# A change to a kernel

A Trainium2 kernel in Tile. Each change is traced through the code before it is run; then its result is given, and at the end why.

## The inputs

From the reference program:

~~~python
kernel_name = 'mk_adj_resnorm_d2_adj_768_a76b01'
~~~

The reference program's inputs, by name, type and shape:

~~~text
x: float32 [128, 64, 768]
adj: bool [128, 64, 64]
L0_gnn_W: float32 [12, 768, 64]
L0_gnn_b: float32 [64]
L0_gnn_w_src: float32 [12, 64, 1]
L0_gnn_w_dst: float32 [12, 64, 1]
L0_gnn_H_w: float32 [768, 768]
L0_gnn_H_b: float32 [768]
L1_gnn_Wq: float32 [768, 768]
L1_gnn_bq: float32 [768]
L1_gnn_Wk: float32 [768, 768]
L1_gnn_bk: float32 [768]
L1_gnn_Wv: float32 [768, 768]
L1_gnn_bv: float32 [768]
L1_gnn_Wf: float32 [768, 768]
L1_gnn_bf: float32 [768]
~~~

## The kernel

This version passes the check below.

~~~python
import math
from contextlib import ExitStack
import concourse.bass as bass
import concourse.tile as tile
from concourse import mybir
from concourse._compat import with_exitstack
from concourse.masks import make_identity
F32 = mybir.dt.float32
U8 = mybir.dt.uint8
AF = mybir.ActivationFunctionType
ALU = mybir.AluOpType
AX = mybir.AxisListType
PSUM = bass.MemoryType.PSUM
DRAM = bass.MemoryType.DRAM
P = 128
N = 64
D = 768
KC = D // P
KH = KC // 2
HALF = D // 2
H0, E0 = 12, 64
H1, E1 = 6, 128
BANK = 512
EP = E0 + 2
LEAKY = 0.2
EPS = 1e-5
NEG = -float(2**60)
X11, X12, X21, X22, S1, S2, S3, S4 = range(8)
W11, W21, W22, T1, T2, T3, N4 = range(7)
TURNS = (
    ("P1", 0, X11, W11),
    ("P6", 1, S2, T2),
    ("P2", 0, X12, W21),
    ("P7", 1, S3, T3),
    ("P5", 2, S1, T1),
    ("P4", 1, X22, N4),
    ("P3", 2, S4, W22),
)
class Beat:
    def __init__(self):
        self.lines = []
        self.soon = []
        self.due = None
    def start(self, line, after=0):
        self.lines.append([after, line])
    def product(self, emit, then):
        emit()
        self.tick()
        self.due = then
    def tick(self):
        due, self.due = self.due, None
        soon, self.soon = self.soon, []
        if due:
            due()
        for work in soon:
            work()
        for line in list(self.lines):
            if line[0] > 0:
                line[0] -= 1
                continue
            wait = next(line[1], None)
            if wait is None:
                self.lines.remove(line)
            else:
                line[0] = wait - 1
    def until(self, there):
        while not there():
            self.tick()
    def drain(self):
        while self.due or self.soon or self.lines:
            self.tick()
@with_exitstack
def two_layers(
    ctx: ExitStack,
    tc: tile.TileContext,
    x: bass.AP,
    xT: bass.AP,
    adj: bass.AP,
    w0: bass.AP,
    b0: bass.AP,
    w_src: bass.AP,
    w_dst: bass.AP,
    h_w: bass.AP,
    h_b: bass.AP,
    wq: bass.AP,
    bq: bass.AP,
    wk: bass.AP,
    bk: bass.AP,
    wv: bass.AP,
    bv: bass.AP,
    wf: bass.AP,
    bf: bass.AP,
    out: bass.AP,
):
    nc = tc.nc
    n_tiles = x.shape[0] // P
    n_quads = n_tiles // 4
    n_pairs = n_tiles // 2
    beat = Beat()
    const = ctx.enter_context(tc.tile_pool(name="const", bufs=1))
    wpool = ctx.enter_context(tc.tile_pool(name="weights", bufs=3))
    dram = ctx.enter_context(tc.tile_pool(name="dram", bufs=1, space=DRAM))
    dense = ctx.enter_context(tc.tile_pool(name="dense", bufs=4, space=PSUM))
    tiny = ctx.enter_context(tc.tile_pool(name="tiny", bufs=3))
    def sb(pool, shape, tag, name, bufs=None, dtype=F32):
        return pool.tile(shape, dtype, tag=tag, name=name, bufs=bufs)
    ident = const.tile([P, P], F32, name="ident")
    make_identity(nc, ident)
    power = const.tile([P, 1], F32, name="power")
    nc.vector.memset(power, -0.5)
    three = const.tile([P, 1], F32, name="three")
    nc.vector.memset(three, 3.0)
    bv_sb = const.tile([P, KC], F32, name="bv_sb")
    bq_sb = const.tile([P, H1], F32, name="bq_sb")
    bk_sb = const.tile([P, H1], F32, name="bk_sb")
    def prepared(w, name, queue, engine):
        t = sb(wpool, [P, 7, KH, HALF], "w", name)
        blocks = w.rearrange("(k c p) (m n) -> k m p c n", k=2, p=P, m=2)
        for at, k, m in ((W11, 0, 0), (W21, 1, 0), (W22, 1, 1), (T3, 0, 1)):
            queue.dma_start(t[:, at], blocks[k, m])
        yield t
        engine.tensor_tensor(t[:, T1], t[:, T3], t[:, W11], ALU.subtract)
        yield
        engine.tensor_tensor(t[:, T2], t[:, W22], t[:, T1], ALU.subtract)
        yield
        engine.tensor_tensor(t[:, T3], t[:, W22], t[:, T3], ALU.subtract)
        engine.tensor_tensor(t[:, N4], t[:, W21], t[:, T2], ALU.subtract)
    def at_once(steps):
        t = next(steps)
        for _ in steps:
            pass
        return t
    def heads(ap, n):
        return ap.rearrange("p (h e) -> p h e", h=n)
    def over_heads(ap, n):
        return ap.unsqueeze(1).to_broadcast([P, n, ap.shape[1]])
    def per_head(ap, k):
        return ap.unsqueeze(2).to_broadcast([P, ap.shape[1], k])
    def row(w, name, pool):
        t = pool.tile([P, w.shape[0]], F32, name=name)
        nc.sync.dma_start(t, w.partition_broadcast(P))
        return t
    def sums_of_tokens(engine, s, b11, b12, b21, b22):
        engine.tensor_tensor(s[:, 0], b21, b22, ALU.add)
        engine.tensor_tensor(s[:, 1], s[:, 0], b11, ALU.subtract)
        yield 1
        engine.tensor_tensor(s[:, 2], b11, b21, ALU.subtract)
        engine.tensor_tensor(s[:, 3], b12, s[:, 1], ALU.subtract)
    def by_token(name, blocks, w, reads):
        sums = [sb(dense, [P, BANK], "dense", f"{name}{i}") for i in range(3)]
        begun = set()
        for what, to, xb, wb in TURNS:
            ps = sums[to][:, 0:HALF]
            def emit():
                for c in range(KH):
                    nc.tensor.matmul(
                        ps,
                        lhsT=blocks[xb][:, c, :],
                        rhs=w[:, wb, c, :],
                        start=(c == 0 and to not in begun),
                        stop=(c == KH - 1),
                        skip_group_check=True,
                    )
            read = reads[what]
            beat.product(emit, lambda read=read, ps=ps: read(ps))
            begun.add(to)
    def variance_to_scale(y, eps, name):
        stats = tiny.tile([P, 2, nc.vector.BN_STATS_DIM], F32, tag="stats", name=f"st_{name}")
        for i in range(2):
            nc.vector.bn_stats(stats[:, i, :], y[:, i * HALF : (i + 1) * HALF])
        mv = tiny.tile([P, nc.vector.BN_AGGR_DIM], F32, tag="mv", name=f"mv_{name}")
        nc.vector.bn_aggr(mv, stats.rearrange("p a b -> p (a b)"))
        rs = tiny.tile([P, 2], F32, tag="rs", name=f"rs_{name}")
        nc.vector.tensor_scalar(rs[:, 0:1], mv[:, 1:2], eps, None, ALU.add)
        nc.vector.tensor_scalar(rs[:, 1:2], mv[:, 0:1], -1.0, None, ALU.mult)
        yield rs
        nc.gpsimd.tensor_tensor(rs[:, 0:1], rs[:, 0:1], power, ALU.pow)
        nc.gpsimd.tensor_tensor(rs[:, 1:2], rs[:, 1:2], rs[:, 0:1], ALU.mult)
    x1_there = [dram.tile([P, D], F32, name=f"x1_there_{t}") for t in range(n_tiles)]
    v_there = [dram.tile([P, D], F32, name=f"v_there_{t}") for t in range(n_tiles)]
    ops_there = [dram.tile([P, 2, 7 * KH, P], F32, name=f"ops_there_{q}") for q in range(n_quads)]
    def phase_a(pa, ps_a, dst_pool):
        w0_sb = at_once(prepared(w0, "w0_sb", nc.scalar, nc.vector))
        def load_xT(p):
            t = sb(pa, [P, KC, 2, P], "xT", f"xT_{p}", 1)
            nc.sync.dma_start(t, xT[:, p])
            return [t[:, 0:KH, 0], t[:, KH:KC, 0], t[:, 0:KH, 1], t[:, KH:KC, 1]]
        def x_blocks(p):
            b = load_xT(p)
            s = sb(pa, [P, 4, KH, P], "sx", f"sx_{p}", 1)
            yield 3
            yield from sums_of_tokens(nc.gpsimd, s, *b)
            blocks[p] = b + [s[:, i] for i in range(4)]
        blocks = {}
        beat.start(x_blocks(0))
        w_dst_sb = row(w_dst, "w_dst_sb", pa)
        w_src_sb = row(w_src, "w_src_sb", pa)
        b0_sb = row(b0, "b0_sb", pa)
        h_b_sb = row(h_b, "h_b_sb", pa)
        h_w_sb = at_once(prepared(h_w, "h_w_sb", nc.scalar, nc.gpsimd))
        nc.sync.dma_start(bv_sb, bv.rearrange("(c p) -> p c", p=P))
        nc.sync.dma_start(bq_sb, bq.rearrange("(c p) -> p c", p=P))
        nc.sync.dma_start(bk_sb, bk.rearrange("(c p) -> p c", p=P))
        wv_sb = at_once(prepared(wv, "wv_sb", nc.scalar, nc.gpsimd))
        step_b = pa.tile([P, HALF], F32, name="step_b")
        nc.gpsimd.tensor_tensor(step_b, h_b_sb[:, 0:HALF], h_b_sb[:, HALF:D], ALU.subtract)
        def tmp(name):
            return sb(pa, [P, D], "tmp", name, 8)
        def part(name):
            return sb(pa, [P, HALF], "part", name, 8)
        def tiles_of(p):
            return 4 * (p // 2) + p % 2, 4 * (p // 2) + p % 2 + 2
        def hidden(p, A, B):
            for S in (A, B):
                t = S["t"]
                S["h"] = sb(pa, [P, H0, EP], "h", f"h_{t}", 3)
                S["th"] = tmp(f"th_{t}")
                nc.gpsimd.memset(S["h"][:, :, E0 : E0 + 1], 1.0)
            u = {}
            def h_of(S, m):
                return S["h"][:, 6 * m : 6 * m + 6, 0:E0]
            def th_of(S, m):
                return heads(S["th"][:, m * HALF : (m + 1) * HALF], 6)
            def half_done(S, m):
                beat.soon.append(lambda: nc.scalar.activation(th_of(S, m), h_of(S, m), AF.Tanh))
            def p1(ps):
                u[1] = part(f"h1_{p}")
                nc.scalar.copy(u[1], ps)
            def p6(ps):
                u[2] = part(f"h2_{p}")
                nc.vector.tensor_tensor(u[2], u[1], ps, ALU.add)
            def p2(ps):
                nc.scalar.copy(h_of(A, 0), heads(ps, 6))
                nc.scalar.activation(th_of(A, 0), heads(ps, 6), AF.Tanh)
            def p7(ps):
                u[3] = part(f"h3_{p}")
                nc.vector.tensor_tensor(u[3], u[1], ps, ALU.add)
            def p5(ps):
                nc.vector.tensor_tensor(h_of(B, 1), heads(u[3], 6), heads(ps, 6), ALU.add)
                half_done(B, 1)
            def p4(ps):
                nc.vector.tensor_tensor(h_of(B, 0), heads(u[1], 6), heads(ps, 6), ALU.add)
                half_done(B, 0)
                beat.start(attend(B), 1)
            def p3(ps):
                nc.vector.tensor_tensor(h_of(A, 1), heads(u[2], 6), heads(ps, 6), ALU.add)
                half_done(A, 1)
                beat.start(attend(A), 1)
            by_token(f"h_{p}_", blocks[p], w0_sb, dict(P1=p1, P2=p2, P3=p3, P4=p4, P5=p5, P6=p6, P7=p7))
        def gate(p, A, B):
            for S in (A, B):
                t = S["t"]
                S["g"] = sb(pa, [P, D], "gate", f"g_{t}", 2)
                S["x"] = sb(pa, [P, D], "x", f"x_{t}", 2)
                nc.sync.dma_start(S["x"], x[t * P : (t + 1) * P, :])
            u = {}
            def g_of(S, m):
                return S["g"][:, m * HALF : (m + 1) * HALF]
            def done(S):
                g = S["g"]
                def steps():
                    nc.scalar.activation(g, g, AF.Tanh, scale=0.5)
                    yield 1
                    S["xg"] = tmp(f"xg_{S['t']}")
                    nc.scalar.activation(S["xg"], g, AF.Identity, bias=three, scale=-1.0)
                    yield 1
                    nc.gpsimd.tensor_tensor(S["xg"], S["xg"], S["x"], ALU.mult)
                beat.start(steps(), 0)
            def p1(ps):
                u[1] = part(f"g1_{p}")
                nc.vector.tensor_tensor(u[1], h_b_sb[:, HALF:D], ps, ALU.add)
                def more():
                    u[4] = part(f"g4_{p}")
                    nc.gpsimd.tensor_tensor(u[4], u[1], step_b, ALU.add)
                beat.soon.append(more)
            def p6(ps):
                u[2] = part(f"g2_{p}")
                nc.vector.tensor_tensor(u[2], u[1], ps, ALU.add)
            def p2(ps):
                nc.vector.tensor_tensor(g_of(A, 0), h_b_sb[:, 0:HALF], ps, ALU.add)
            def p7(ps):
                u[3] = part(f"g3_{p}")
                nc.vector.tensor_tensor(u[3], u[1], ps, ALU.add)
            def p5(ps):
                nc.vector.tensor_tensor(g_of(B, 1), u[3], ps, ALU.add)
            def p4(ps):
                nc.vector.tensor_tensor(g_of(B, 0), u[4], ps, ALU.add)
                done(B)
            def p3(ps):
                nc.vector.tensor_tensor(g_of(A, 1), u[2], ps, ALU.add)
                done(A)
            by_token(f"g_{p}_", blocks[p], h_w_sb, dict(P1=p1, P2=p2, P3=p3, P4=p4, P5=p5, P6=p6, P7=p7))
        def value(p):
            A, B = tiles_of(p)
            u = {}
            def kept(t, m, name):
                r = part(name)
                to = v_there[t][:, m * HALF : (m + 1) * HALF]
                beat.soon.append(lambda: nc.sync.dma_start(to, r))
                return r
            def p1(ps):
                u[1] = part(f"v1_{p}")
                nc.scalar.copy(u[1], ps)
            def p6(ps):
                u[2] = part(f"v2_{p}")
                nc.vector.tensor_tensor(u[2], u[1], ps, ALU.add)
            def p2(ps):
                nc.scalar.copy(kept(A, 0, f"v11_{p}"), ps)
            def p7(ps):
                u[3] = part(f"v3_{p}")
                nc.vector.tensor_tensor(u[3], u[1], ps, ALU.add)
            def p5(ps):
                nc.vector.tensor_tensor(kept(B, 1, f"v22_{p}"), u[3], ps, ALU.add)
            def p4(ps):
                nc.vector.tensor_tensor(kept(B, 0, f"v21_{p}"), u[1], ps, ALU.add)
            def p3(ps):
                nc.vector.tensor_tensor(kept(A, 1, f"v12_{p}"), u[2], ps, ALU.add)
            by_token(f"v_{p}_", x1_blocks.pop(p), wv_sb, dict(P1=p1, P2=p2, P3=p3, P4=p4, P5=p5, P6=p6, P7=p7))
        def attend(S):
            t, h, th = S["t"], S["h"], S["th"]
            bc = tmp(f"bc_{t}")
            nc.gpsimd.tensor_tensor(bc, th, w_dst_sb, ALU.mult)
            yield 1
            dst = tiny.tile([P, H0], F32, tag="dst", name=f"dst_{t}")
            nc.vector.tensor_reduce(dst, heads(bc, H0), AX.X, ALU.add)
            yield 1
            there = sb(dst_pool, [P, H0], "dst", f"there_{t}", 4)
            nc.sync.dma_start(there, dst)
            for b in range(2):
                rows = slice(b * N, (b + 1) * N)
                nc.sync.dma_start(
                    bc[rows, :],
                    there[rows, :].rearrange("j h -> (j h)").partition_broadcast(N),
                )
            nc.gpsimd.tensor_tensor(th, th, w_src_sb, ALU.mult)
            yield 2
            src = tiny.tile([P, H0], F32, tag="src", name=f"src_{t}")
            nc.vector.tensor_reduce(src, heads(th, H0), AX.X, ALU.add)
            yield 1
            d = tmp(f"d_{t}")
            dh = heads(d, H0)
            nc.gpsimd.tensor_tensor(
                dh, bc.rearrange("p (j h) -> p h j", h=H0), over_heads(S["bias"], H0), ALU.add
            )
            yield 1
            m = tiny.tile([P, H0], F32, tag="m0", name=f"m0_{t}")
            nc.vector.tensor_reduce(m, dh, AX.X, ALU.max)
            nc.vector.tensor_tensor(m, m, src, ALU.add)
            nc.vector.scalar_tensor_tensor(m, m, LEAKY, m, ALU.mult, ALU.max)
            up = tiny.tile([P, H0], F32, tag="up", name=f"up_{t}")
            nc.vector.tensor_tensor(up, src, m, ALU.subtract)
            low = tiny.tile([P, H0], F32, tag="low", name=f"low_{t}")
            nc.vector.scalar_tensor_tensor(low, src, LEAKY, m, ALU.mult, ALU.subtract)
            nc.gpsimd.tensor_tensor(
                h[:, :, 0:E0], h[:, :, 0:E0], over_heads(b0_sb, H0), ALU.add
            )
            yield 1
            e = tmp(f"e_{t}")
            nc.vector.scalar_tensor_tensor(heads(e, H0), dh, LEAKY, per_head(low, N), ALU.mult, ALU.add)
            nc.vector.tensor_tensor(dh, dh, per_head(up, N), ALU.add)
            yield 1
            nc.scalar.activation(e, e, AF.Exp)
            nc.scalar.activation(d, d, AF.Exp)
            hx = sb(pa, [P, 6, EP], "hx", f"hx_{t}", 2)
            hp = h.rearrange("p (c r) e -> p r c e", r=2)
            nc.sync.dma_start(hx[0:N, :, 0 : E0 + 1], hp[N:P, 0, :, 0 : E0 + 1])
            nc.sync.dma_start(hx[N:P, :, 0 : E0 + 1], hp[0:N, 1, :, 0 : E0 + 1])
            yield 1
            nc.vector.tensor_tensor(d, d, e, ALU.max)
            yield 1
            sT_ps = sb(ps_a, [P, 2 * BANK], "turned", f"sT_ps_{t}", 1)
            for c in range(KC):
                nc.tensor.transpose(sT_ps[:, c * P : (c + 1) * P], d[:, c * P : (c + 1) * P], ident)
            yield 1
            sT = tmp(f"sT_{t}")
            nc.scalar.copy(sT, sT_ps[:, 0:D])
            yield 1
            f_ps = sb(ps_a, [P, 2 * BANK], "f", f"f_ps_{t}", 1)
            for hd in range(H0):
                r = hd % 2
                at = r * BANK + hd // 2 * EP
                for b in range(2):
                    rows = slice(r * N, (r + 1) * N)
                    nc.tensor.matmul(
                        f_ps[b * N : (b + 1) * N, at : at + E0 + 1],
                        lhsT=sT[rows, hd // 2 * P + b * N : hd // 2 * P + (b + 1) * N],
                        rhs=(h[rows, hd, 0 : E0 + 1] if r == b else hx[rows, hd // 2, 0 : E0 + 1]),
                        start=True,
                        stop=True,
                    )
                if hd == 5:
                    yield 1
            yield 1
            f_ps = f_ps.rearrange("p (r n) -> p r n", r=2)[:, :, 0 : 6 * EP]
            f_ps = f_ps.rearrange("p r (c e) -> p r c e", c=6)
            r = tiny.tile([P, 2, 6, 1], F32, tag="r0", name=f"r0_{t}")
            nc.vector.reciprocal(r, f_ps[:, :, :, E0 : E0 + 1])
            f = sb(pa, [P, D], "y", f"f_{t}", 3)
            nc.vector.tensor_tensor(
                f.rearrange("p (c r e) -> p r c e", r=2, c=6),
                f_ps[:, :, :, 0:E0],
                r.to_broadcast([P, 2, 6, E0]),
                ALU.mult,
            )
            e = tmp(f"elu_{t}")
            nc.vector.tensor_scalar(e, f, 0.0, None, ALU.min)
            yield 1
            nc.scalar.activation(e, e, AF.Exp)
            yield 1
            nc.vector.scalar_tensor_tensor(f, e, -1.0, f, ALU.add, ALU.max)
            nc.vector.scalar_tensor_tensor(f, S["g"], 1.0, f, ALU.add, ALU.mult)
            nc.vector.tensor_tensor(f, f, S["xg"], ALU.add)
            yield 1
            scale = variance_to_scale(f, 4.0 * EPS, f"0_{t}")
            rs = next(scale)
            yield 1
            next(scale, None)
            yield 1
            nc.scalar.activation(f, f, AF.Identity, bias=rs[:, 1:2], scale=rs[:, 0:1])
            yield 1
            nc.sync.dma_start(x1_there[t], f)
            x1T_ps = sb(ps_a, [P, 2 * BANK], "turned", f"x1T_ps_{t}", 1)
            for c in range(KC):
                nc.tensor.transpose(x1T_ps[:, c * P : (c + 1) * P], f[:, c * P : (c + 1) * P], ident)
            yield 1
            p, side = S["p"], S["side"]
            if p not in x1_all:
                x1_all[p] = sb(pa, [P, 8, KH, P], "x1b", f"x1b_{p}", 1)
            xo = x1_all[p]
            nc.scalar.copy(
                xo[:, 2 * side : 2 * side + 2].rearrange("p k c t -> p (k c t)"), x1T_ps[:, 0:D]
            )
            turned[p] = turned.get(p, 0) + 1
            if turned[p] == 2:
                yield 1
                yield from sums_of_tokens(nc.gpsimd, xo[:, S1 : S4 + 1], *[xo[:, i] for i in range(4)])
                x1_blocks[p] = [xo[:, i] for i in range(8)]
                yield 1
                there = ops_there[p // 2][:, p % 2]
                nc.sync.dma_start(there[:, 0 : 2 * KH], xo[:, 0:2].rearrange("p k c t -> p (k c) t"))
                nc.sync.dma_start(there[:, 2 * KH : 7 * KH], xo[:, 3:8].rearrange("p k c t -> p (k c) t"))
        x1_all, x1_blocks, turned = {}, {}, {}
        def masks(p, A, B):
            a8 = sb(pa, [P, 2, N], "a8", f"a8_{p}", 2, U8)
            q, i = p // 2, p % 2
            nc.sync.dma_start(a8, adj[:, q, i : i + 3 : 2, :])
            bias = sb(pa, [P, 2, N], "bias", f"bias_{p}", 2)
            nc.vector.tensor_scalar(bias, a8, 1.0, -NEG, ALU.subtract, ALU.mult)
            A["bias"], B["bias"] = bias[:, 0, :], bias[:, 1, :]
        beat.drain()
        for p in range(n_pairs):
            ta, tb = tiles_of(p)
            A = {"t": ta, "p": p, "side": 0}
            B = {"t": tb, "p": p, "side": 1}
            masks(p, A, B)
            beat.until(lambda: p in blocks)
            hidden(p, A, B)
            gate(p, A, B)
            blocks.pop(p)
            if p + 1 < n_pairs:
                beat.start(x_blocks(p + 1), 1)
            if p:
                beat.until(lambda: p - 1 in x1_blocks)
                value(p - 1)
        beat.until(lambda: n_pairs - 1 in x1_blocks)
        value(n_pairs - 1)
        beat.drain()
    with (
        tc.tile_pool(name="pa", bufs=1) as pa,
        tc.tile_pool(name="ps_a", bufs=1, space=PSUM) as ps_a,
        tc.tile_pool(name="dst_there", bufs=1, space=DRAM) as dst_pool,
        tc.manual_schedule(),
    ):
        phase_a(pa, ps_a, dst_pool)
    def phase_b(pb, ps_b):
        wq_sb = at_once(prepared(wq, "wq_sb", nc.scalar, nc.vector))
        wk_sb = at_once(prepared(wk, "wk_sb", nc.scalar, nc.gpsimd))
        wf_sb = at_once(prepared(wf, "wf_sb", nc.scalar, nc.gpsimd))
        bf_sb = row(bf, "bf_sb", pb)
        def last_bias():
            for m, parts in enumerate((((0, W11), (1, W21)), ((0, W11), (0, T1), (1, W22)))):
                ps = sb(dense, [P, BANK], "dense", f"bias_ps_{m}")[:, 0:HALF]
                steps = [(k * KH + c, wb, c) for k, wb in parts for c in range(KH)]
                for i, (at, wb, c) in enumerate(steps):
                    nc.tensor.matmul(
                        ps,
                        lhsT=bv_sb[:, at : at + 1].to_broadcast([P, P]),
                        rhs=wf_sb[:, wb, c, :],
                        start=(i == 0),
                        stop=(i == len(steps) - 1),
                    )
                to = bf_sb[:, m * HALF : (m + 1) * HALF]
                nc.vector.tensor_tensor(to, to, ps, ALU.add)
        def part(name):
            return sb(pb, [P, HALF], "part", name, 8)
        def load(q):
            Q = {"q": q}
            ops = sb(pb, [P, 7 * KH, 2, P], "ops", f"ops_{q}", 1)
            for i in range(2):
                nc.sync.dma_start(ops[:, :, i, :], ops_there[q][:, i])
            b = [ops[:, k * KH : (k + 1) * KH].rearrange("p c i t -> p c (i t)") for k in range(7)]
            Q["blocks"] = b[0:2] + [None] + b[2:7]
            a8 = sb(pb, [P, 4, N], "a8", f"a8b_{q}", 2, U8)
            nc.sync.dma_start(a8, adj[:, q])
            bias = sb(pb, [P, 4, N], "bias", f"biasb_{q}", 2)
            nc.vector.tensor_scalar(bias, a8, 1.0, -NEG, ALU.subtract, ALU.mult)
            Q["bias"] = bias
            Q["v"] = []
            for i in range(4):
                v = sb(pb, [P, 2, HALF], "v", f"v_{q}_{i}", 4)
                there = v_there[4 * q + i].rearrange("(b j) n -> j b n", b=2)
                for r in range(2):
                    nc.sync.dma_start(v[r * N : (r + 1) * N], there[:, :, r * HALF : (r + 1) * HALF])
                Q["v"].append(v)
            Q["c"] = [sb(pb, [P, 2, KH, 2, P], "cT", f"cT_{q}_{i}", 3) for i in range(2)]
            return Q
        def by_feature(name, blocks, w, f, b_sb, r):
            sums = [sb(dense, [P, BANK], "dense", f"{name}{i}") for i in range(3)]
            begun = set()
            lo, hi = b_sb[:, f : f + 1], b_sb[:, f + 3 : f + 4]
            T = 2 * P
            u = {}
            def more(i, ps):
                u[i] = part(f"{name}u{i}")[:, 0:T]
                nc.vector.tensor_tensor(u[i], u[1], ps, ALU.add)
            def p1(ps):
                u[1] = part(f"{name}u1")[:, 0:T]
                nc.scalar.copy(u[1], ps)
            def p2(ps):
                nc.scalar.activation(r[:, 0, 0:T], ps, AF.Identity, bias=lo)
            def p5(ps):
                nc.vector.scalar_tensor_tensor(r[:, 1, T : 2 * T], ps, hi, u[3], ALU.add, ALU.add)
            def p4(ps):
                nc.vector.scalar_tensor_tensor(r[:, 0, T : 2 * T], ps, lo, u[1], ALU.add, ALU.add)
            def p3(ps):
                nc.vector.scalar_tensor_tensor(r[:, 1, 0:T], ps, hi, u[2], ALU.add, ALU.add)
            reads = dict(P1=p1, P2=p2, P3=p3, P4=p4, P5=p5, P6=lambda ps: more(2, ps), P7=lambda ps: more(3, ps))
            for what, to, xb, wb in TURNS:
                ps = sums[to][:, 0:T]
                def emit():
                    for c in range(KH):
                        nc.tensor.matmul(
                            ps,
                            lhsT=w[:, wb, c, f * P : (f + 1) * P],
                            rhs=blocks[xb][:, c, :],
                            start=(c == 0 and to not in begun),
                            stop=(c == KH - 1),
                            skip_group_check=True,
                        )
                read = reads[what]
                beat.product(emit, lambda read=read, ps=ps: read(ps))
                begun.add(to)
        def slab(Q, f, qT, kT):
            q = Q["q"]
            s_ps = sb(ps_b, [P, 4, 2, N], "s", f"s_ps_{q}_{f}", 1)
            for r in range(2):
                for i in range(4):
                    for b in range(2):
                        at = slice(i * P + b * N, i * P + (b + 1) * N)
                        nc.tensor.matmul(
                            s_ps[b * N : (b + 1) * N, i, r, :],
                            lhsT=qT[:, r, at],
                            rhs=kT[:, r, at],
                            start=True,
                            stop=True,
                        )
            yield 1
            s = sb(pb, [P, 4, 2, N], "s", f"s_{q}_{f}", 2)
            s3 = s.rearrange("p i r j -> p (i r) j")
            nc.vector.tensor_tensor(
                s, s_ps, Q["bias"].unsqueeze(2).to_broadcast([P, 4, 2, N]), ALU.add
            )
            m = tiny.tile([P, 8], F32, tag="m1", name=f"m1_{q}_{f}")
            nc.vector.tensor_reduce(m, s3, AX.X, ALU.max)
            yield 1
            nc.vector.tensor_tensor(s3, s3, per_head(m, N), ALU.subtract)
            yield 1
            nc.scalar.activation(s, s, AF.Exp, scale=1.0 / math.sqrt(E1))
            yield 1
            d = tiny.tile([P, 8], F32, tag="d1", name=f"d1_{q}_{f}")
            nc.vector.tensor_reduce(d, s3, AX.X, ALU.add)
            rd = tiny.tile([P, 8], F32, tag="r1", name=f"r1_{q}_{f}")
            nc.vector.reciprocal(rd, d)
            yield 1
            nc.vector.tensor_tensor(s3, s3, per_head(rd, N), ALU.mult)
            yield 1
            sT_ps = sb(ps_b, [P, 4, P], "turned", f"sT1_ps_{q}_{f}", 1)
            for i in range(4):
                nc.tensor.transpose(sT_ps[:, i, :], s[:, i].rearrange("p r j -> p (r j)"), ident)
            yield 1
            sT = sb(pb, [P, 4, P], "sT", f"sT1_{q}_{f}", 2)
            nc.scalar.copy(sT, sT_ps)
            yield 1
            c_ps = sb(ps_b, [P, 2, 4, P], "c", f"c_ps_{q}_{f}", 1)
            for i in range(4):
                for r in range(2):
                    rows = slice(r * N, (r + 1) * N)
                    for b in range(2):
                        nc.tensor.matmul(
                            c_ps[:, r, i, b * N : (b + 1) * N],
                            lhsT=Q["v"][i][rows, b, f * E1 : (f + 1) * E1],
                            rhs=sT[rows, i, b * N : (b + 1) * N],
                            start=True,
                            stop=True,
                        )
            yield 1
            for i in range(2):
                to = Q["c"][i][:, :, f]
                src = c_ps.rearrange("p r (k i) t -> p r i k t", i=2)[:, :, i]
                (nc.scalar.copy if i == 0 else nc.vector.tensor_copy)(to, src)
        def operands(Q, i):
            q, c = Q["q"], Q["c"][i]
            s = sb(pb, [P, 4, KH, P], "sc", f"sc_{q}_{i}", 2)
            b = [c[:, 0, :, 0], c[:, 1, :, 0], c[:, 0, :, 1], c[:, 1, :, 1]]
            yield from sums_of_tokens(nc.vector, s, *b)
            Q["ob", i] = b + [s[:, k] for k in range(4)]
        def rows_of(Q, i):
            q = Q["q"]
            for k in range(2):
                t = 4 * q + 2 * k + i
                y = sb(pb, [P, D], "y", f"y_{t}", 4)
                nc.sync.dma_start(y, x1_there[t])
                Q["y", i, k] = y
            yield 2
            for k in range(2):
                y = Q["y", i, k]
                nc.gpsimd.tensor_tensor(y, y, bf_sb, ALU.add)
                yield 1
        def output(Q, i):
            q = Q["q"]
            ya, yb = Q["y", i, 0], Q["y", i, 1]
            lo, hi = slice(0, HALF), slice(HALF, D)
            u = {}
            name = f"o_{q}_{i}_"
            def with_rows(k, of, y, m):
                def work():
                    u[k] = part(f"{name}{k}")
                    nc.gpsimd.tensor_tensor(u[k], u[of], y[:, m], ALU.add)
                beat.soon.append(work)
            def p1(ps):
                u[1] = part(f"{name}1")
                nc.scalar.copy(u[1], ps)
                with_rows(4, 1, yb, lo)
            def p6(ps):
                u[2] = part(f"{name}2")
                nc.vector.tensor_tensor(u[2], u[1], ps, ALU.add)
                with_rows(5, 2, ya, hi)
            def p2(ps):
                nc.vector.tensor_tensor(ya[:, lo], ya[:, lo], ps, ALU.add)
            def p7(ps):
                u[3] = part(f"{name}3")
                nc.vector.tensor_tensor(u[3], u[1], ps, ALU.add)
                nc.vector.tensor_tensor(u[3], u[3], yb[:, hi], ALU.add)
            def p5(ps):
                nc.vector.tensor_tensor(yb[:, hi], u[3], ps, ALU.add)
            def p4(ps):
                nc.vector.tensor_tensor(yb[:, lo], u[4], ps, ALU.add)
                beat.start(normed(yb, 4 * q + 2 + i), 0)
            def p3(ps):
                nc.vector.tensor_tensor(ya[:, hi], u[5], ps, ALU.add)
                beat.start(normed(ya, 4 * q + i), 0)
            by_token(name, Q["ob", i], wf_sb, dict(P1=p1, P2=p2, P3=p3, P4=p4, P5=p5, P6=p6, P7=p7))
        def normed(y, t):
            scale = variance_to_scale(y, EPS, f"1_{t}")
            rs = next(scale)
            yield 1
            next(scale, None)
            yield 1
            nc.scalar.activation(y, y, AF.Identity, bias=rs[:, 1:2], scale=rs[:, 0:1])
            yield 1
            nc.sync.dma_start(out[t * P : (t + 1) * P, :], y)
        Q = load(0)
        last_bias()
        before = None
        for q in range(n_quads):
            for f in range(3):
                qT = sb(pb, [P, 2, 4 * P], "qT", f"qT_{q}_{f}", 1)
                by_feature(f"q_{q}_{f}_", Q["blocks"], wq_sb, f, bq_sb, qT)
                kT = sb(pb, [P, 2, 4 * P], "kT", f"kT_{q}_{f}", 1)
                if f == 2 and before:
                    beat.start(rows_of(before, 1))
                    beat.start(operands(before, 1))
                by_feature(f"k_{q}_{f}_", Q["blocks"], wk_sb, f, bk_sb, kT)
                beat.start(slab(Q, f, qT, kT), 1)
            Q["blocks"] = None
            if before:
                beat.until(lambda: ("ob", 1) in before)
                output(before, 1)
            beat.start(rows_of(Q, 0))
            beat.until(lambda: not any(g.__name__ == "slab" for w, g in beat.lines))
            beat.start(operands(Q, 0))
            beat.until(lambda: ("ob", 0) in Q)
            nxt = load(q + 1) if q + 1 < n_quads else None
            output(Q, 0)
            before, Q = Q, nxt
        beat.start(rows_of(before, 1))
        beat.start(operands(before, 1))
        beat.until(lambda: ("ob", 1) in before)
        output(before, 1)
        beat.drain()
    with (
        tc.tile_pool(name="pb", bufs=1) as pb,
        tc.tile_pool(name="ps_b", bufs=1, space=PSUM) as ps_b,
        tc.manual_schedule(),
    ):
        phase_b(pb, ps_b)
def kernel(**inputs):
    import numpy as np
    import concourse.bacc as bacc
    from concourse.bass_utils import run_bass_kernel_spmd
    def of(name, shape=None):
        a = np.asarray(inputs[name])
        return a if shape is None else a.reshape(shape)
    tokens = 128 * 64
    quads = tokens // P // 4
    arrays = {
        "x": of("x", (tokens, D)),
        "xT": of("x", (quads, 2, 2, P, KC, P)).transpose(5, 0, 2, 4, 1, 3).reshape(P, 2 * quads, KC, 2, P),
        "adj": of("adj").reshape(quads, 4, P, N).transpose(2, 0, 1, 3),
        "w0": of("L0_gnn_W").transpose(1, 0, 2).reshape(D, D),
        "b0": of("L0_gnn_b"),
        "w_src": of("L0_gnn_w_src", (D,)),
        "w_dst": of("L0_gnn_w_dst", (D,)),
        "h_w": of("L0_gnn_H_w").T,
        "h_b": of("L0_gnn_H_b"),
        "wq": of("L1_gnn_Wq"),
        "bq": of("L1_gnn_bq"),
        "wk": of("L1_gnn_Wk"),
        "bk": of("L1_gnn_bk"),
        "wv": of("L1_gnn_Wv"),
        "bv": of("L1_gnn_bv"),
        "wf": of("L1_gnn_Wf"),
        "bf": of("L1_gnn_bf"),
    }
    arrays = {f"in_{k}": np.ascontiguousarray(v) for k, v in arrays.items()}
    nc = bacc.Bacc("TRN2", target_bir_lowering=False, num_devices=1)
    args = [
        nc.dram_tensor(k, v.shape, mybir.dt.from_np(v.dtype), kind="ExternalInput").ap()
        for k, v in arrays.items()
    ]
    args.append(nc.dram_tensor("out", (tokens, D), F32, kind="ExternalOutput").ap())
    with tile.TileContext(nc) as tc:
        two_layers(tc, *args)
    r = run_bass_kernel_spmd(nc, [arrays], core_ids=[0])
    return r.results[0]["out"].reshape(128, N, D)
~~~

## The check

Each version is built for the chip and then run in the instruction-level simulator with its race detector on. The run must end, and the outputs must be finite and agree with the reference within bounds. A version can fail by a data race, a semaphore race, a deadlock, NaN or inf, wrong values, a read of memory that it has not written, or a refusal by the build. The simulator fills memory that was never written with NaN and refuses most reads of bytes that still belong to an earlier tile. Tile gives a tile its slot at its first write; tiles of one tag take their slots in the order in which the code first writes them, while other ready work may be reordered; a deadlock over slots is found when the kernel is built. The race detector takes semaphore waits and drains, with what follows from them, as order. Queue order serves between TensorE's matmuls and transposes, except in the row-tile case below; on another engine it does not order a compute instruction's write after an earlier compute instruction's read, whatever the distance. It also counts as data races, when nothing orders them, two engines on one PSUM bank and 32-partition quadrant, reads included; two matmuls from different row tiles of one tiling mode into one bank and quadrant; and two Pool instructions in which different Q7 cores both read or both write the same 16 partitions, the cores being counted from each operand's start partition. A wait on an engine's compute instruction covers its earlier compute instructions. Most reads of SBUF or PSUM bytes last written under another tensor's name are refused, padding included.

## Change 1, to the kernel above

~~~diff
--- before.py
+++ after.py
@@ -27,6 +27,7 @@
 NEG = -float(2**60)
 X11, X12, X21, X22, S1, S2, S3, S4 = range(8)
 W11, W21, W22, T1, T2, T3, N4 = range(7)
+PLACES = {X11: 0, X12: 1, X22: 2, S1: 3, S2: 4, S3: 5, S4: 6}
 TURNS = (
     ("P1", 0, X11, W11),
     ("P6", 1, S2, T2),
@@ -120,9 +121,9 @@
             queue.dma_start(t[:, at], blocks[k, m])
         yield t
         engine.tensor_tensor(t[:, T1], t[:, T3], t[:, W11], ALU.subtract)
-        yield
+        yield 1
         engine.tensor_tensor(t[:, T2], t[:, W22], t[:, T1], ALU.subtract)
-        yield
+        yield 1
         engine.tensor_tensor(t[:, T3], t[:, W22], t[:, T3], ALU.subtract)
         engine.tensor_tensor(t[:, N4], t[:, W21], t[:, T2], ALU.subtract)
     def at_once(steps):
@@ -179,6 +180,7 @@
     x1_there = [dram.tile([P, D], F32, name=f"x1_there_{t}") for t in range(n_tiles)]
     v_there = [dram.tile([P, D], F32, name=f"v_there_{t}") for t in range(n_tiles)]
     ops_there = [dram.tile([P, 2, 7 * KH, P], F32, name=f"ops_there_{q}") for q in range(n_quads)]
+    ready = {}
     def phase_a(pa, ps_a, dst_pool):
         w0_sb = at_once(prepared(w0, "w0_sb", nc.scalar, nc.vector))
         def load_xT(p):
@@ -462,6 +464,9 @@
             if p:
                 beat.until(lambda: p - 1 in x1_blocks)
                 value(p - 1)
+        for name, w in (("wq_sb", wq), ("wk_sb", wk)):
+            ready[name] = prepared(w, name, nc.scalar, nc.gpsimd)
+            ready[name] = next(ready[name]), beat.start(ready[name], 6)
         beat.until(lambda: n_pairs - 1 in x1_blocks)
         value(n_pairs - 1)
         beat.drain()
@@ -473,8 +478,7 @@
     ):
         phase_a(pa, ps_a, dst_pool)
     def phase_b(pb, ps_b):
-        wq_sb = at_once(prepared(wq, "wq_sb", nc.scalar, nc.vector))
-        wk_sb = at_once(prepared(wk, "wk_sb", nc.scalar, nc.gpsimd))
+        wq_sb, wk_sb = ready["wq_sb"][0], ready["wk_sb"][0]
         wf_sb = at_once(prepared(wf, "wf_sb", nc.scalar, nc.gpsimd))
         bf_sb = row(bf, "bf_sb", pb)
         def last_bias():
@@ -493,13 +497,14 @@
                 nc.vector.tensor_tensor(to, to, ps, ALU.add)
         def part(name):
             return sb(pb, [P, HALF], "part", name, 8)
-        def load(q):
-            Q = {"q": q}
-            ops = sb(pb, [P, 7 * KH, 2, P], "ops", f"ops_{q}", 1)
+        def load_block(q, k):
+            t = sb(pb, [P, KH, 2, P], f"ops{k}", f"ops_{q}_{k}", 1)
+            at = PLACES[k] * KH
             for i in range(2):
-                nc.sync.dma_start(ops[:, :, i, :], ops_there[q][:, i])
-            b = [ops[:, k * KH : (k + 1) * KH].rearrange("p c i t -> p c (i t)") for k in range(7)]
-            Q["blocks"] = b[0:2] + [None] + b[2:7]
+                nc.sync.dma_start(t[:, :, i, :], ops_there[q][:, i, at : at + KH, :])
+            return t.rearrange("p c i t -> p c (i t)")
+        def load(Q):
+            q = Q["q"]
             a8 = sb(pb, [P, 4, N], "a8", f"a8b_{q}", 2, U8)
             nc.sync.dma_start(a8, adj[:, q])
             bias = sb(pb, [P, 4, N], "bias", f"biasb_{q}", 2)
@@ -512,9 +517,7 @@
                 for r in range(2):
                     nc.sync.dma_start(v[r * N : (r + 1) * N], there[:, :, r * HALF : (r + 1) * HALF])
                 Q["v"].append(v)
-            Q["c"] = [sb(pb, [P, 2, KH, 2, P], "cT", f"cT_{q}_{i}", 3) for i in range(2)]
-            return Q
-        def by_feature(name, blocks, w, f, b_sb, r):
+        def by_feature(name, blocks, w, f, b_sb, r, then=None):
             sums = [sb(dense, [P, BANK], "dense", f"{name}{i}") for i in range(3)]
             begun = set()
             lo, hi = b_sb[:, f : f + 1], b_sb[:, f + 3 : f + 4]
@@ -550,6 +553,8 @@
                 read = reads[what]
                 beat.product(emit, lambda read=read, ps=ps: read(ps))
                 begun.add(to)
+                if then:
+                    then(xb)
         def slab(Q, f, qT, kT):
             q = Q["q"]
             s_ps = sb(ps_b, [P, 4, 2, N], "s", f"s_ps_{q}_{f}", 1)
@@ -604,11 +609,19 @@
                             stop=True,
                         )
             yield 1
+            if f == 0:
+                Q["c"] = [sb(pb, [P, 2, KH, 2, P], "cT", f"cT_{q}_{i}", 3) for i in range(2)]
             for i in range(2):
                 to = Q["c"][i][:, :, f]
                 src = c_ps.rearrange("p r (k i) t -> p r i k t", i=2)[:, :, i]
                 (nc.scalar.copy if i == 0 else nc.vector.tensor_copy)(to, src)
+            if f == 2:
+                Q["done"] = True
+                if q + 1 < n_quads:
+                    load(quads[q + 1])
         def operands(Q, i):
+            while not Q.get("done"):
+                yield 1
             q, c = Q["q"], Q["c"][i]
             s = sb(pb, [P, 4, KH, P], "sc", f"sc_{q}_{i}", 2)
             b = [c[:, 0, :, 0], c[:, 1, :, 0], c[:, 0, :, 1], c[:, 1, :, 1]]
@@ -669,34 +682,30 @@
             nc.scalar.activation(y, y, AF.Identity, bias=rs[:, 1:2], scale=rs[:, 0:1])
             yield 1
             nc.sync.dma_start(out[t * P : (t + 1) * P, :], y)
-        Q = load(0)
+        blocks = {xb: load_block(0, xb) for _, _, xb, _ in TURNS}
+        quads = {q: {"q": q} for q in range(n_quads)}
+        Q, before = quads[0], None
+        load(Q)
         last_bias()
-        before = None
-        for q in range(n_quads):
+        for q in range(n_quads + 1):
             for f in range(3):
-                qT = sb(pb, [P, 2, 4 * P], "qT", f"qT_{q}_{f}", 1)
-                by_feature(f"q_{q}_{f}_", Q["blocks"], wq_sb, f, bq_sb, qT)
-                kT = sb(pb, [P, 2, 4 * P], "kT", f"kT_{q}_{f}", 1)
-                if f == 2 and before:
-                    beat.start(rows_of(before, 1))
-                    beat.start(operands(before, 1))
-                by_feature(f"k_{q}_{f}_", Q["blocks"], wk_sb, f, bk_sb, kT)
-                beat.start(slab(Q, f, qT, kT), 1)
-            Q["blocks"] = None
-            if before:
-                beat.until(lambda: ("ob", 1) in before)
-                output(before, 1)
-            beat.start(rows_of(Q, 0))
-            beat.until(lambda: not any(g.__name__ == "slab" for w, g in beat.lines))
-            beat.start(operands(Q, 0))
-            beat.until(lambda: ("ob", 0) in Q)
-            nxt = load(q + 1) if q + 1 < n_quads else None
-            output(Q, 0)
-            before, Q = Q, nxt
-        beat.start(rows_of(before, 1))
-        beat.start(operands(before, 1))
-        beat.until(lambda: ("ob", 1) in before)
-        output(before, 1)
+                if q < n_quads:
+                    qT = sb(pb, [P, 2, 4 * P], "qT", f"qT_{q}_{f}", 1)
+                    by_feature(f"q_{q}_{f}_", blocks, wq_sb, f, bq_sb, qT)
+                if f < 2 and before:
+                    beat.start(operands(before, f))
+                    beat.start(rows_of(before, f))
+                if q < n_quads:
+                    kT = sb(pb, [P, 2, 4 * P], "kT", f"kT_{q}_{f}", 1)
+                    then = None
+                    if f == 2 and q + 1 < n_quads:
+                        then = lambda xb: blocks.update({xb: load_block(q + 1, xb)})
+                    by_feature(f"k_{q}_{f}_", blocks, wk_sb, f, bk_sb, kT, then)
+                    beat.start(slab(Q, f, qT, kT), 1)
+                if f < 2 and before:
+                    beat.until(lambda: ("ob", f) in before)
+                    output(before, f)
+            before, Q = Q, quads.get(q + 1)
         beat.drain()
     with (
         tc.tile_pool(name="pb", bufs=1) as pb,
~~~

### Trace

1. Hunks in order.
 - `PLACES`: maps a block index to its place in `ops_there`.
 - `prepared`: its bare yields become `yield 1`.
 - `ready = {}`: a new dictionary.
 - End of phase A: wq and wk go into wpool tag "w" (3 slots), with steps on Pool through the beat.
 - Start of phase B: takes both from `ready`.
 - `load_block`: seven tags ops0 and ops3 style, bufs=1, replace the tag "ops".
 - `load(Q)`: bias and v only.
 - `by_feature`: gains `then`.
 - `slab`: creates cT at f == 0; at f == 2 it sets "done" and loads the next quad.
 - `operands`: polls "done".
 - Main loop: runs to n_quads + 1 and has both outputs of a quad in the next trip.

2. Sizes: 8192 rows give n_tiles 64, n_quads 16, n_pairs 32. Each ops block is 3*2*128*4 = 3072 B; seven make 21504 B, equal to the old [P, 21, 2, P] tile. PSUM in phase B stays at 4 + 1 + 1 + 2 = 8 banks.

3. `ready[name] = next(ready[name]), beat.start(ready[name], 6)`. The right side is evaluated left to right while `ready[name]` is still the generator, so the tuple is (tile, None) and `[0]` is the tile. The generator then yields 1, so `line[0] = wait - 1` is 0, and it ends with None and is removed. A bare yield would have returned None and dropped the line early; the second hunk prevents that. `at_once` ignores yielded values.

4. Are the weight slots free? wq's first DMA needs the slot of w0, whose last reader is `hidden(31)`. wk needs that of h_w, last read in `gate(31)`. Both calls have emitted every matmul before the new lines, since `product` emits at once. `value(31)` still needs wv, which holds the third slot; wf takes that one only in phase B, after `beat.drain()`. The ACT queue thus waits only on instructions written before. No cycle.

5. Are all seven entries of wq and wk written before use? The DMAs fill W11, W21, W22 and T3; the generator writes T1, T2, T3, N4, and `drain` loops while `self.lines` is not empty. Phase B reads them afterwards, and Tile supplies the waits. The Pool operands are SBUF, all from partition 0.

6. Block places. Phase A writes `there[:, 0 : 2 * KH]` from xo 0:2 and `2 * KH : 7 * KH` from xo 3:8, so places are X11 0, X12 1, X22 2, S1 to S4 3 to 6. `PLACES` says the same. TURNS uses X11, S2, X12, S3, S1, X22, S4: each once, X21 never. Both sides of the DMA are [128, 3, 128].

7. Does replacing a block mid-product lose data? `then(xb)` runs after `beat.product(emit, ...)`, so the three matmuls on `blocks[xb]` are already written. It is the k product of f == 2, the last user in quad q. The new tile waits for those matmuls through its bufs=1 slot. The lambda's `q` is current when called. For q = 15, `then` is None.

8. Slab clock. After `beat.start(slab, 1)`, tick 1 counts down, tick 2 emits s_ps, and stages follow at ticks 3 to 11; c_ps matmuls fall on tick 10, final copies on 11. In trip q + 1, q products are ticks 1-7 and k products 8-14. Hence "done" and `load` happen at tick 11. `slab(Q, 0)` of the new quad starts after 14 and reads `Q["bias"]` at tick 17: set by then. v has 4 slots, and all readers of the old quad's v are written by tick 10, so the reload finds releases behind it.

9. `operands(before, 0)` starts after tick 7, polls at 8, 9, 10, and at 11 sees "done", since the slab's line stands earlier in the list. It fetches `Q["c"]` only after the poll. "ob" is set at tick 12; output products take 15-21.

10. cT has 3 slots and two tiles per quad. `slab(q+1, 0)` writes both new tiles at tick 14 + 11 = 25. Is cT_q_0 finished? Its readers are the operand sums at 11-12 and the output matmuls at 15-21, all written before 25. cT_q_1 lives until the f = 1 output. Live at once: cT_q_1 and the two new ones, three exactly. In the next trip cT_q_1 is long released. The count holds in the first trip too, where only two are written.

11. qT and kT, bufs=1. k's last read closes at tick 1 after the slab starts, s_ps matmuls are written at tick 2, and the next qT is first written by the P2 read at tick 4 of the next q product, or later where an output lies between. The old readers precede the new writes.

12. y, 4 slots. `rows_of(before, 0)` writes two at tick 8; their `normed` lines end by tick 25. `rows_of(before, 1)` comes at tick 29 with two more, done by about 46. sc holds two in the same manner. For part, at most one left from k plus five from the output stand against 8.

13. Last trip, q = 16: no q or k products. f = 0: `until` ticks; y is loaded at 1, biased at 3 and 4, and "ob" comes at 12. f = 1 is tighter: "done" is already true, so "ob" is set on the second tick while rows_of has only loaded. `Q["y", 1, k]` exists from the first tick. Can output read y before bf is added? The P1 tick adds bf to ya; the P6 tick runs p1's read and queues `with_rows(4, ...)` in `soon`, which runs one tick later because `tick` swapped `soon` out before `due()`; that same P6 tick adds bf to yb. So yb is read a tick after its addition, and ya's first use, `with_rows(5, ...)` or p2, comes later still. Correct by one tick.

14. f = 2 of trip 16 does nothing; `quads.get(17)` is None and `drain` finishes `normed`. At q = 15 the slab's load is guarded by `q + 1 < n_quads`. All 64 tiles are output.

15. Dense PSUM: at a group's start only sums[2] of the previous one has a pending read, and that read runs in the first tick, so four slots serve output after k as well. `last_bias` is unchanged. c_ps keeps each row tile in its own bank (index r), which satisfies the Trainium skill's PSUM page: different row tiles may not access the same PSUM bank at the same time.

16. Weighing: no tag waits on a later-written reader and no tile is read before its write. The riskiest new access is the write of cT_{q+1}_1 into the third-slot budget, closed by output products at ticks 15-21 ahead of the copies at 25; next is yb in the last trip, closed by the `soon` swap in `tick`. The forecast is that the version passes.

Verdict before the run: it passes the check (chance of passing: 90 in 100).

### Result

The version passed the check. It also gave the right result on a Trainium2 chip.

## Why change 1 passed

A near version read memory that it had not written, or went out of bounds:

~~~text
RuntimeError: Attempt to read data for sbuf tensor cT_0_0_11558 (id: 2009) accessed memory that's potentially conflicting with
  - g_63_10935 (line 107, id: 1916)
  - v3_31_11283 (line 107, id: 1970)
~~~

From that version to this one:

~~~diff
--- before.py
+++ after.py
@@ -616,7 +616,11 @@
                 src = c_ps.rearrange("p r (k i) t -> p r i k t", i=2)[:, :, i]
                 (nc.scalar.copy if i == 0 else nc.vector.tensor_copy)(to, src)
-            if f == 2 and q + 1 < n_quads:
-                load(quads[q + 1])
+            if f == 2:
+                Q["done"] = True
+                if q + 1 < n_quads:
+                    load(quads[q + 1])
         def operands(Q, i):
+            while not Q.get("done"):
+                yield 1
             q, c = Q["q"], Q["c"][i]
             s = sb(pb, [P, 4, KH, P], "sc", f"sc_{q}_{i}", 2)
~~~

The easiest place to break is the moved start of `operands(before, f)`. The old loop waited with `beat.until(lambda: not any(g.__name__ == "slab" for w, g in beat.lines))` before `operands(Q, 0)`. The change removes that wait and starts `operands(before, 0)` after the seven q products of the next trip.

Counted from `beat.start(slab(Q, f, qT, kT), 1)` at f == 2, the slab first emits at tick 2 and makes its final copies into `Q["c"][i][:, :, f]` at tick 11. The operands line first runs at tick 8. `while not Q.get("done"): yield 1` holds it until tick 11. The slab's line stands earlier in `beat.lines`, so the copies and `Q["done"] = True` come first.

The near version lacks the flag and the poll. Its sums at tick 8 would read all three f columns of `cT_0_0` while column 2 had no write in program order. The message names `cT_0_0_11558` over `g_63_10935` and `v3_31_11283`, phase A tiles whose bytes were still there. The message does not name the reading instruction; the first `operands` sums are the likely one.

The deciding rule, from the check, is that most reads of SBUF or PSUM bytes last written under another tensor's name are refused. Tile can order a read only after writes already traced.

The trace in hindsight. The forecast was right. Steps 8 and 9 decided it: final slab copies at tick 11, polls at 8, 9 and 10, fetch of `Q["c"]` after the poll. Recounting agrees, as do the cT copies at tick 25 after output products at 15-21, and the last trip, where yb is biased at the P6 tick and read one tick later. The pass settles the doubts about the three cT slots and the weight slots taken at the end of phase A. Step 16 ranked the cT slot budget as the riskiest access; the near run shows that the "done" poll of step 9 was the more fragile place.

To carry over. When a software-pipelined loop drops a wait for all pending stages and starts a consumer in the next trip, count ticks from the last producer's start to its final write. Check that a flag set after that write holds back the consumer's first read.
